# Attention prologue and first-super softmax maxima: last projection block split on TensorE and woven into the first max items, maxima of super 0 added by a matmul, leads and initial loads re-planned

A Trainium2 kernel in raw Bass, reviewed for correctness before it was run.

## The reference

~~~python
import numpy as np
import jax
import jax.numpy as jnp
def _softmax(x, axis=-1):
    return jax.nn.softmax(x, axis=axis)
def _gelu(x):
    return jax.nn.gelu(x, approximate=True)
def _silu(x):
    return jax.nn.silu(x)
def _sigmoid(x):
    return jax.nn.sigmoid(x)
def _layernorm(x, axis=-1, eps=1e-05):
    m = jnp.mean(x, axis=axis, keepdims=True)
    v = jnp.var(x, axis=axis, keepdims=True)
    return (x - m) / jnp.sqrt(v + eps)
def _scatter_add(tgt, idx, src, axis=0):
    return tgt.at[idx].add(src)
def _segment_sum(src, seg, n):
    return jax.ops.segment_sum(src, seg, n)
kernel_name = 'mk_seq_postln_d1_jaxref_r8_39c0b5'
def setup_inputs(seed: int=0):
    np.random.seed(seed)
    _w = jnp.asarray
    def _L0_attn_setup():
        import jax, jax.numpy as jnp
        import numpy as np
        from math import sqrt
        N_HEAD = 16
        W_SCALE = 0.02
        def _reference_tuple_inner(x, W_dq, W_uq, W_dkv, W_uk, W_uv, W_o):
            B, T, C = x.shape
            nh = N_HEAD
            hs = C // nh
            n_kvl = W_dkv.shape[0]
            k_eff = (W_dq.T @ W_uq.T @ W_uk).reshape(nh, hs, n_kvl)
            v_eff = jnp.transpose((W_uv.T @ W_o.T).reshape(n_kvl, nh, hs), (1, 0, 2))
            c_kv = x @ W_dkv.T
            q = x @ W_dq.T @ W_uq.T
            q = q.reshape(B, T, nh, hs)
            q_lat = jnp.einsum('bqhd,hdl->bhql', q, k_eff)
            attn = jnp.einsum('bhql,bkl->bhqk', q_lat, c_kv) / sqrt(hs)
            causal = jnp.tril(jnp.ones((T, T), dtype=bool))
            attn = jnp.where(causal[None, None], attn, -jnp.inf)
            attn = jax.nn.softmax(attn, axis=-1)
            y_lat = jnp.einsum('bhqk,bkl->bhql', attn, c_kv)
            y = jnp.einsum('bhql,hld->bqhd', y_lat, v_eff).reshape(B, T, C)
            return (y, c_kv)
        key = jax.random.key(seed)
        ks = jax.random.split(key, 7)
        B, T, C = (2, 256, 128)
        QL, KVL = (64, 64)
        return {'x': jax.random.normal(ks[0], (B, T, C), dtype=jnp.float32), 'W_dq': jax.random.normal(ks[1], (QL, C), dtype=jnp.float32) * W_SCALE, 'W_uq': jax.random.normal(ks[2], (C, QL), dtype=jnp.float32) * W_SCALE, 'W_dkv': jax.random.normal(ks[3], (KVL, C), dtype=jnp.float32) * W_SCALE, 'W_uk': jax.random.normal(ks[4], (C, KVL), dtype=jnp.float32) * W_SCALE, 'W_uv': jax.random.normal(ks[5], (C, KVL), dtype=jnp.float32) * W_SCALE, 'W_o': jax.random.normal(ks[6], (C, C), dtype=jnp.float32) * W_SCALE}
    _L0_attn_in = _L0_attn_setup()
    def _L0_ffn_setup():
        import jax, jax.numpy as jnp
        import numpy as np
        NUM_GROUPS = 2
        EXPERT_CAPACITY = 80
        NUM_SELECTED = 2
        key = jax.random.key(seed)
        k1, k2, k3, k4 = jax.random.split(key, 4)
        B, S, H, E, F = (4, 256, 128, 8, 512)
        return {'input_emb': jax.random.normal(k1, (B, S, H), dtype=jnp.float32), 'w_router': jax.random.normal(k2, (H, E), dtype=jnp.float32) * 0.02, 'wi': jax.random.normal(k3, (E, H, F), dtype=jnp.float32) * 0.02, 'wo': jax.random.normal(k4, (E, F, H), dtype=jnp.float32) * 0.02}
    _L0_ffn_in = _L0_ffn_setup()
    _d = {'L0_attn_x': _L0_attn_in['x'], 'L0_attn_W_dq': _L0_attn_in['W_dq'], 'L0_attn_W_uq': _L0_attn_in['W_uq'], 'L0_attn_W_dkv': _L0_attn_in['W_dkv'], 'L0_attn_W_uk': _L0_attn_in['W_uk'], 'L0_attn_W_uv': _L0_attn_in['W_uv'], 'L0_attn_W_o': _L0_attn_in['W_o'], 'L0_ffn_w_router': _L0_ffn_in['w_router'], 'L0_ffn_wi': _L0_ffn_in['wi'], 'L0_ffn_wo': _L0_ffn_in['wo']}
    _x0 = _d['L0_attn_x']
    _d['L0_attn_x'] = jax.random.normal(jax.random.fold_in(jax.random.key(seed), 1), (1, 2048, 128), dtype=_x0.dtype)
    del _x0
    return _d
def reference(L0_attn_x, L0_attn_W_dq, L0_attn_W_uq, L0_attn_W_dkv, L0_attn_W_uk, L0_attn_W_uv, L0_attn_W_o, L0_ffn_w_router, L0_ffn_wi, L0_ffn_wo):
    def _L0_attn_ref(x, W_dq, W_uq, W_dkv, W_uk, W_uv, W_o):
        import jax, jax.numpy as jnp
        import numpy as np
        from math import sqrt
        N_HEAD = 16
        W_SCALE = 0.02
        def _reference_tuple_inner(x, W_dq, W_uq, W_dkv, W_uk, W_uv, W_o):
            B, T, C = x.shape
            nh = N_HEAD
            hs = C // nh
            n_kvl = W_dkv.shape[0]
            k_eff = (W_dq.T @ W_uq.T @ W_uk).reshape(nh, hs, n_kvl)
            v_eff = jnp.transpose((W_uv.T @ W_o.T).reshape(n_kvl, nh, hs), (1, 0, 2))
            c_kv = x @ W_dkv.T
            q = x @ W_dq.T @ W_uq.T
            q = q.reshape(B, T, nh, hs)
            q_lat = jnp.einsum('bqhd,hdl->bhql', q, k_eff)
            attn = jnp.einsum('bhql,bkl->bhqk', q_lat, c_kv) / sqrt(hs)
            causal = jnp.tril(jnp.ones((T, T), dtype=bool))
            attn = jnp.where(causal[None, None], attn, -jnp.inf)
            attn = jax.nn.softmax(attn, axis=-1)
            y_lat = jnp.einsum('bhqk,bkl->bhql', attn, c_kv)
            y = jnp.einsum('bhql,hld->bqhd', y_lat, v_eff).reshape(B, T, C)
            return (y, c_kv)
        return _reference_tuple_inner(x, W_dq, W_uq, W_dkv, W_uk, W_uv, W_o)[0]
    def _L0_ffn_ref(input_emb, w_router, wi, wo):
        import jax, jax.numpy as jnp
        import numpy as np
        NUM_GROUPS = 2
        EXPERT_CAPACITY = 80
        NUM_SELECTED = 2
        B, S, H = input_emb.shape
        E = w_router.shape[1]
        G = NUM_GROUPS
        T = B * S // G
        C = EXPERT_CAPACITY
        K = NUM_SELECTED
        x = input_emb.reshape(G, T, H)
        router_logits = jnp.einsum('gth,he->gte', x.astype(jnp.float32), w_router.astype(jnp.float32))
        router_probs = jax.nn.softmax(router_logits, axis=-1)
        gate, idx = jax.lax.top_k(router_probs, K)
        mask = jax.nn.one_hot(idx, E, dtype=jnp.float32)
        mask_kt = jnp.swapaxes(mask, 1, 2).reshape(G, K * T, E)
        pos = jnp.cumsum(mask_kt, axis=1) * mask_kt - 1.0
        pos = jnp.swapaxes(pos.reshape(G, K, T, E), 1, 2)
        disp_k = jax.nn.one_hot(pos, C, dtype=jnp.float32) * mask[..., None]
        dispatch = disp_k.sum(axis=2)
        combine = jnp.einsum('gtk,gtkec->gtec', gate, disp_k)
        expert_in = jnp.einsum('gtec,gth->egch', dispatch, x)
        h = jax.nn.relu(jnp.einsum('egch,ehf->egcf', expert_in, wi))
        expert_out = jnp.einsum('egcf,efh->egch', h, wo)
        y = jnp.einsum('gtec,egch->gth', combine, expert_out)
        return y.reshape(B, S, H)
    x = L0_attn_x
    x = _layernorm(x + _L0_attn_ref(x, L0_attn_W_dq, L0_attn_W_uq, L0_attn_W_dkv, L0_attn_W_uk, L0_attn_W_uv, L0_attn_W_o), axis=-1)
    x = _layernorm(x + _L0_ffn_ref(x, L0_ffn_w_router, L0_ffn_wi, L0_ffn_wo), axis=-1)
    return x
_drawn_inputs = setup_inputs
def setup_inputs(seed=0):
    import zlib
    import numpy as np
    out = dict(_drawn_inputs(seed))
    spreads = {}
    factors = {'L0_attn_W_dq': 8.0,
     'L0_attn_W_uq': 8.0,
     'L0_attn_W_dkv': 8.0,
     'L0_attn_W_uk': 8.0,
     'L0_attn_W_uv': 8.0,
     'L0_attn_W_o': 8.0,
     'L0_ffn_w_router': 6.068,
     'L0_ffn_wi': 6.957,
     'L0_ffn_wo': 5.789}
    for name, (base, spread) in spreads.items():
        noise = np.random.default_rng([zlib.crc32(name.encode()), seed]).standard_normal(out[name].shape)
        drawn = base * np.exp(spread * noise) if base else spread * noise
        out[name] = jnp.asarray(drawn.astype(out[name].dtype))
    for name, factor in factors.items():
        out[name] = (out[name] * factor).astype(out[name].dtype)
    return out
~~~

## The kernel before

This version passed the check below.

Parts that the change does not touch are left out, as marked.

~~~python
from contextlib import ExitStack
import numpy as np
import concourse.bass as bass
from concourse import mybir
P = 128
T, C = 2048, 128
HEADS, HD = 16, 8
LAT = 64
QUERIES = 512
SUPERS = T // QUERIES
TILES = T // P
QT = QUERIES // P
HG = 4
GROUPS = HEADS // HG
UNITS = SUPERS * GROUPS
PARTS = 3
COPIES = (PARTS + 2, PARTS)
SPLITS = 3
STORES = (2, 1)
MROW = 126
VC = HD + 1
PRING = 12
SRING = 3
AHEAD = 1
EARLY = 16
LEAD = 5
ITEM_WORK = 2400
RUSH, RUSH_WORK = 20, 3000
LAG = 2
BIG = -1e38
EXPERTS, FF, CAP = 8, 512, 80
MOE_GROUPS = 2
MT = TILES // MOE_GROUPS
SLOTS = EXPERTS * CAP
ZERO_ROW = SLOTS
TRASH = SLOTS + 1
IN_ROWS = TRASH + 2 * MT * P
FC = FF // P
ST = SLOTS // P
PIECE = 2
PIECES = MT // PIECE
BLENDED = 2
BT = BLENDED * PIECE
EPS = 1e-5
F32, BF16, U32 = mybir.dt.float32, mybir.dt.bfloat16, mybir.dt.uint32
ALU = mybir.AluOpType
ACT = mybir.ActivationFunctionType
AX = mybir.AxisListType
def super_of(u):
    return u // GROUPS
def unit_steps(u):
    return QT * (super_of(u) + 1)
STEPS = [(u, j) for u in range(UNITS) for j in range(unit_steps(u))]
FIRST = [sum(unit_steps(v) for v in range(u)) for u in range(UNITS + 1)]
NSTEP = len(STEPS)
# ... lines 56 to 59 left out
def max_items(u):
    return [(qt, h, c) for qt in range(QT) for h in range(HG) for c in range(super_of(u) + 1)]
ITEMS_BEFORE = [0]
for _u in range(UNITS):
    ITEMS_BEFORE.append(ITEMS_BEFORE[-1] + len(max_items(_u)))
def max_step(u):
    return max(0, FIRST[u] - LEAD - 1)
def item_work(i):
    u, qt, _, c = ALL_ITEMS[i]
    return 60 + (QUERIES if c < super_of(u) else (qt + 1) * P)
def woven():
    per_step = [[] for _ in STEPS]
    i, b, work = len(ALL_ITEMS) - 1, FIRST[UNITS - 1], 0
# ... lines 73 to 83 left out
ALL_ITEMS = [(u, *it) for u in range(UNITS) for it in max_items(u)]
WOVEN = woven()
# ... lines 86 to 124 left out
SCHEDULE = schedule()
LAST = max(x[0] for x in SCHEDULE)
TASKS = [[x[1:] for x in SCHEDULE if x[0] == b] for b in range(LAST + 1)]
ORDERED = [x for b in TASKS for x in b]
ITEMS_AFTER = [ITEMS_BEFORE[AHEAD] + EARLY + sum(len(gap) for row in WOVEN[:b + 1] for gap in row) for b in range(NSTEP)]
FILLED = ("max_rows", "y_turn", "norm_out", "logits", "top2", "combine")
CONSUMER = {"max_turn": "scalar", "y_turn": "vector", "x1_turn": "scalar", "logits": "vector", "count": "vector",
            "in_turn": "scalar", "dispatch": "scalar", "gated_turn": "scalar", "blend": "vector", "expert_h": "scalar", "expert_o": "vector"}
TURNS = [x for x in ORDERED if x[0] in CONSUMER]
TURN = {x: n for n, x in enumerate(TURNS)}
TAIL_TURN = sum(1 for b in TASKS[:NSTEP + LAG] for x in b if x[0] in CONSUMER)
TAIL_BANKS = (7, 0, 1, 2, 3, 4, 5)
# ... lines 137 to 145 left out
def program(nc, x_d, wdq_d, wuq_d, wdkv_d, wuk_d, wuv_d, wo_d, router_d, wi_d, wo2_d, out_d):
    ctx = ExitStack()
    with ctx:
        def sb(name, shape, dt=F32):
            return ctx.enter_context(nc.sbuf_tensor(name, shape, dt))
        def sem(name):
            return ctx.enter_context(nc.semaphore(name))
        parts_d = [nc.dram_tensor(f"parts_{n}", (COPIES[i], C, T), BF16, kind="Internal").ap() for i, n in enumerate("kq")]
        exp_in_d = nc.dram_tensor("exp_in", (IN_ROWS, C), F32, kind="Internal").ap()
        exp_out_d = [nc.dram_tensor(f"exp_out_{g}", (SLOTS + 1, C), F32, kind="Internal").ap() for g in range(MOE_GROUPS)]
# ... lines 156 to 186 left out
        uq_uk, keffT, veff = early(8, LAT, LAT), early(9, LAT, C), early(10, LAT, C)
        qw, kw, vw = early(11, C, C), early(12, C, C), early(13, C, C)
        ident = sb("ident", [P, P])
        ident16 = sb("ident16", [P, P], BF16)
        ones16 = sb("ones16", [P, P], BF16)
        tri16 = sb("tri16", [P, P], BF16)
        later16 = sb("later16", [P, P], BF16)
        causal = sb("causal", [P, QUERIES])
        iota_e = sb("iota_e", [P, EXPERTS])
        trash1 = sb("trash1", [P, 2 * MT])
        unused = [sb(f"unused{i}", [P, QUERIES], BF16) for i in range(2)]
        part_max = [sb(f"part_max{i}", [P, QT * HG, SUPERS]) for i in range(2)]
        neg_max = sb("neg_max", [P, QT * HG])
        max16 = [sb(f"max16_{i}", [P, QT, 2, HG], BF16) for i in range(2)]
        maxT = [sb(f"maxT{i}", [2 * HG, QUERIES], BF16) for i in range(2)]
        recip = sb("recip", [P, HEADS, 1])
        res = sb("res", [P, QT, C])
        stats = sb("stats", [P, QT, 6])
        mv = sb("mv", [P, QT, 2])
        var = sb("var", [P, QT])
        lnv = sb("lnv", [P, QT])
# ... lines 208 to 223 left out
        over = sb("over", [P, 2 * MT])
        away = sb("away", [P, 2 * MT])
        slot_in = sb("slot_in", [P, 2 * MT], U32)
        slot_out = sb("slot_out", [P, 2 * MT], U32)
        einT = sb("einT", [P, SLOTS])
        x1T = einT[:, 0:QUERIES]
        hT = [sb(f"hT{i}", [P, FC, CAP]) for i in range(2)]
        back2 = sb("back2", [P, MT, C])
        ein = back2[:, 0:ST, :]
        scT = [ctx.enter_context(nc.psum_tensor(f"scT{i}", [P, QUERIES], F32)) for i in range(SRING)]
        sc = [ctx.enter_context(nc.psum_tensor(f"sc{i}", [P, QUERIES], F32)) for i in range(SRING)]
        acc = ctx.enter_context(nc.psum_tensor("acc", [P, QUERIES], F32))
        ms = ctx.enter_context(nc.psum_tensor("ms", [P, QUERIES], F32))
        BANKS = [t[:, :] for t in (*scT, *sc, acc, ms)]
        s_w = sem("s_w")
        s_router = sem("s_router")
        s_x = [sem(f"s_x{i}") for i in range(SUPERS)]
        s_ffw = sem("s_ffw")
        s_const = sem("s_const")
        s_const_v = sem("s_const_v")
        s_rows = sem("s_rows")
        q_rows = sem("q_rows")
        q_rows0 = sem("q_rows0")
        w_made = sem("w_made")
        w_kept = sem("w_kept")
        xT_made = sem("xT_made")
        xT_kept = sem("xT_kept")
# ... lines 251 to 294 left out
        def take_bank(eng, task):
            n = TURN[task]
            before = [m for m in range(n) if bank_of(m) == bank_of(n)]
            if before:
                eng.wait_ge(empty[CONSUMER[TURNS[before[-1]][0]]], emptied(before[-1]))
        def kq_banks(i):
            return (sc[0], sc[1]) if i % 2 == 0 else (acc, ms)
        def moe_rows(k):
            piece = k - PIECES * (MOE_GROUPS - 1)
            if 0 <= piece < BLENDED:
                return blended[:, piece * PIECE:(piece + 1) * PIECE, :]
            return x[:, k * PIECE:(k + 1) * PIECE, :]
        def token_rows(d, a, b):
            return d[a * P:b * P, :].rearrange("(n p) c -> p n c", p=P)
        block = ctx.enter_context(nc.Block())
        @block.sync
        def _(sp):
            for dst, src in ((wuq, wuq_d), (wuk, wuk_d), (wo, wo_d), (wdq, wdq_d), (wuv, wuv_d), (wdkv, wdkv_d)):
                sp.dma_start(dst, src).then_inc(s_w, 16)
            def clear_slots():
                sp.wait_ge(s_const, 3)
                sp.dma_start(exp_in_d[0:SLOTS, :].rearrange("(n p) c -> p n c", p=P),
                             causal[:, 0:C].unsqueeze(1).to_broadcast([P, ST, C])).then_inc(cleared, 16)
                for g in range(MOE_GROUPS):
                    sp.dma_start(exp_out_d[g][ZERO_ROW:ZERO_ROW + 1, :], causal[0:1, 0:C]).then_inc(cleared, 16)
            def store_parts(i, n):
                sp.wait_ge(kq_mid, 2 * i + n + 1)
                sp.wait_ge(kq_lo, 2 * i + n + 1)
                for first in range(0, COPIES[n], PARTS):
                    count = min(PARTS, COPIES[n] - first)
                    sp.dma_start(parts_d[n].rearrange("b c t -> c b t")[:, first:first + count, i * QUERIES:(i + 1) * QUERIES],
                                 split[2 * (i % SPLITS) + n][:, 0:count, :]).then_inc(parts_out[2 * (i % SPLITS) + n], 16)
            def load_products(n, a, b, done, heads=(0, HEADS)):
                lo, hi = heads
                rows = PARTS * HD
                all_rows = parts_d[n].rearrange("b (d h) t -> (b d) h t", h=HEADS)
                dst = kT[:, :, a * QUERIES:b * QUERIES] if n == 0 else qT[a % 2][:, :, :]
                for turn in range(PARTS):
                    first = turn * HD if n == 0 else 0
                    sp.dma_start(dst[turn * rows:(turn + 1) * rows, lo:hi, :],
                                 all_rows[first:first + rows, lo:hi, a * QUERIES:b * QUERIES]).then_inc(done, 16)
            for n in range(2):
                store_parts(0, n)
            for n in range(2):
                sp.wait_ge(*((s_rows, 1) if n == 0 else (q_rows0, 1)))
                sp.wait_ge(parts_out[n], 16 * STORES[n])
                load_products(n, 0, 1, kq_first[0], (0, HG))
            for n in range(2):
# ... lines 343 to 348 left out
            for n in range(2):
                sp.wait_ge(*((s_rows, 2) if n == 0 else (q_rows, 1)))
                sp.wait_ge(parts_out[2 + n], 16 * STORES[n])
                load_products(n, 1, 2, kq_in[1])
            sp.wait_ge(s_rows, SUPERS)
            for i in range(2, SUPERS):
                for n in range(2):
                    store_parts(i, n)
            clear_slots()
            for i in range(2, SUPERS):
                sp.wait_ge(parts_out[2 * (i % SPLITS)], 16 * STORES[0] * (i // SPLITS + 1))
                load_products(0, i, i + 1, kq_in[i])
            for b in range(LAST + 1):
                if b == FIRST[GROUPS]:
                    for i in range(SUPERS):
                        sp.wait_ge(parts_out[2 * (i % SPLITS) + 1], 16 * STORES[1] * (i // SPLITS + 1))
                    sp.wait_ge(v_made, SUPERS)
                    sp.dma_start(wi[:, :, :], wi_d.rearrange("e h f -> h e f")).then_inc(s_ffw, 16)
                    sp.dma_start(wo2[:, :, :, :], wo2_d.rearrange("e (f p) h -> p e f h", p=P)).then_inc(s_ffw, 16)
                for name, arg in TASKS[b]:
                    if name == "max_turn" and arg in (GROUPS + 1, 2 * GROUPS + 1):
                        s = super_of(arg) + 1
                        sp.wait_ge(scT_made, HG * FIRST[GROUPS * (s - 1)])
                        load_products(1, s, s + 1, kq_in[s])
                    if name == "expert_o" and arg[1] in (EXPERTS // 2 - 1, EXPERTS - 1):
                        g, e = arg
                        e0 = e + 1 - EXPERTS // 2
                        sp.wait_ge(o_kept, EXPERTS * g + e + 1)
                        sp.dma_start(exp_out_d[g][e0 * CAP:(e + 1) * CAP, :].rearrange("(e p) h -> p e h", p=CAP),
                                     x[0:CAP, g * MT + e0:g * MT + e + 1, :]).then_inc(o_out, 16)
                    if name == "slots" and arg < MOE_GROUPS - 1:
                        sp.wait_ge(scattered, 16 * 2 * MT)
                        sp.dma_start(ein, exp_in_d[0:SLOTS, :].rearrange("(n p) c -> p n c", p=P)).then_inc(ein_in, 16)
                    if name == "norm_out" and arg[0] == "moe":
                        k = arg[1]
                        sp.wait_ge(out_ready, k + 1)
                        sp.dma_start(token_rows(out_d, k * PIECE, (k + 1) * PIECE),
                                     moe_rows(k)).then_inc(s_out, 16)
            sp.wait_ge(s_out, 16 * PIECES * MOE_GROUPS)
        @block.gpsimd
        def _(pool):
            nc.gpsimd.memset(ident[:, :], 0.0).then_inc(s_const, 1)
            nc.gpsimd.memset(ones16[:, :], 1.0).then_inc(s_const, 1)
            nc.gpsimd.memset(causal[:, :], 0.0).then_inc(s_const, 1)
            pool.wait_ge(s_const, 3)
            nc.gpsimd.affine_select(out=ident[:, :], in_=ident[:, :], compare_op=ALU.not_equal, fill=1.0, base=0,
                                    pattern=[[-1, P]], channel_multiplier=1).then_inc(s_const, 1)
            pool.wait_ge(s_const, 4)
            nc.gpsimd.tensor_copy(ident16[:, :], ident[:, :]).then_inc(s_const, 1)
            nc.gpsimd.affine_select(out=tri16[:, :], in_=ones16[:, :], compare_op=ALU.is_ge, fill=0.0, base=0,
                                    pattern=[[1, P]], channel_multiplier=-1).then_inc(s_const, 1)
            nc.gpsimd.memset(later16[:, :], 0.0).then_inc(s_const, 1)
            pool.wait_ge(s_const, 7)
            nc.gpsimd.affine_select(out=later16[:, :], in_=later16[:, :], compare_op=ALU.is_ge, fill=BIG, base=0,
                                    pattern=[[1, P]], channel_multiplier=-1).then_inc(s_const, 1)
            tri = causal[:, QUERIES - P:QUERIES]
            nc.gpsimd.affine_select(out=tri, in_=tri, compare_op=ALU.is_ge, fill=BIG, base=0,
                                    pattern=[[-1, P]], channel_multiplier=1).then_inc(s_const, 1)
            one_pair = 0x3F803F80
            def fill_k(i):
                rows = kT[P // 2:P, :, i * QUERIES:(i + 1) * QUERIES].bitcast(U32)
                nc.gpsimd.memset(rows, one_pair).then_inc(s_rows, 1)
            pool.wait_ge(s_const, 9)
            fill_k(0)
            fill_k(1)
            nc.gpsimd.memset(qT[1][P // 2:P, :, :].bitcast(U32), 0).then_inc(q_rows, 1)
            for i in range(2, SUPERS):
                fill_k(i)
            pool.wait_ge(s_rows, SUPERS)
            pool.wait_ge(q_rows, 1)
            nc.gpsimd.iota(iota_e[:, :], [[1, EXPERTS]], base=0, channel_multiplier=0,
                           allow_small_or_imprecise_dtypes=True).then_inc(s_const, 1)
            nc.gpsimd.iota(trash1[:, :], [[P, 2 * MT]], base=TRASH + 1, channel_multiplier=1,
                           allow_small_or_imprecise_dtypes=True).then_inc(s_const, 1)
            def scatter(g):
                pool.wait_ge(slots_done, g + 1)
                pool.wait_ge(cleared, 16 * (1 + MOE_GROUPS))
                for n in range(2 * MT):
                    pool.indirect_dma_start(exp_in_d[:, :], bass.IndirectOffsetOnAxis(slot_in[:, n:n + 1], 0),
                                            x1[:, g * MT + n % MT, :], None).then_inc(scattered, 16)
            def gather(g):
                pool.wait_ge(o_out, 16 * 2 * (g + 1))
                if g:
                    pool.wait_ge(out_ready, PIECES * g)
                last = g == MOE_GROUPS - 1
                for i in range(BT if last else 0, MT):
# ... lines 435 to 439 left out
            for b in range(LAST + 1):
                for name, arg in TASKS[b]:
                    if name == "slots" and arg < MOE_GROUPS - 1:
                        scatter(arg)
                    if name == "norm_ln" and arg[0] == "attn" and arg[1] < SUPERS - 1:
                        k = arg[1]
                        pool.wait_ge(attn_kept, k + 1)
                        nc.gpsimd.tensor_tensor(res[:, :, :], res[:, :, :], x[:, k * QT:(k + 1) * QT, :], ALU.add).then_inc(summed, 1)
                    if name == "one_hot":
                        pool.wait_ge(scT_made, HG * NSTEP)
                        nc.gpsimd.iota(numbers, [[1, SLOTS]], base=1, channel_multiplier=0,
                                       allow_small_or_imprecise_dtypes=True).then_inc(numbered, 1)
                    if name == "send_back":
                        gather(arg)
        @block.scalar
        def _(act):
            for i in range(SUPERS):
                act.dma_start(x[:, i * QT:(i + 1) * QT, :], token_rows(x_d, i * QT, (i + 1) * QT)).then_inc(s_x[i], 16)
            act.dma_start(router[:, :], router_d).then_inc(s_router, 16)
            nc.scalar.preload_act_table_set("natural_log_exp_and_others")
            for i in range(SUPERS):
                for n in range(2):
                    k = 2 * i + n
                    act.wait_ge(kq_made, k + 1)
                    if i >= SPLITS:
                        act.wait_ge(parts_out[2 * (i % SPLITS) + n], 16 * STORES[n])
                    nc.scalar.activation(split[2 * (i % SPLITS) + n][:, 0, :], kq_banks(i)[n][:, :], ACT.Copy).then_inc(kq_hi, 1)
                for n in range(2):
                    k = 2 * i + n
                    act.wait_ge(kq_r1, k + 1)
                    nc.scalar.activation(split[2 * (i % SPLITS) + n][:, 1, :], rest[n], ACT.Copy).then_inc(kq_mid, 1)
                act.wait_ge(v_made, i + 1)
                act.wait_ge(s_const_v, 1)
                nc.scalar.activation(v[:, i * QT:(i + 1) * QT, :, 0:HD],
                                     scT[2][:, :].rearrange("p (n h d) -> p n h d", n=QT, h=HEADS), ACT.Copy).then_inc(v_kept, 1)
            def keep_maxT(u, bank):
                if u >= 2:
                    act.wait_ge(max_in[u % 2], 16 * (u // 2))
                nc.scalar.activation(maxT[u % 2][:, :], bank.bitcast(BF16)[0:2 * HG, 0:QUERIES], ACT.Copy).then_inc(maxT_kept, 1)
            def max_to_rows(u):
                act.wait_ge(maxT_kept, u + 1)
                g = u % GROUPS
                act.dma_start(qT[super_of(u) % 2][MROW:MROW + 2, g * HG:(g + 1) * HG, :], maxT[u % 2][:, :]).then_inc(max_in[u % 2], 16)
            for u in range(AHEAD):
                act.wait_ge(w_made, 4 + u)
                keep_maxT(u, ms[:, :])
                max_to_rows(u)
            def exps(b):
                u, j = STEPS[b]
                width = QUERIES - first_query(u, j)
                for n in range(HG * b, HG * b + HG):
                    act.wait_ge(scT_made, n + 1)
                    if n >= PRING:
                        act.wait_ge(pv_done, (n - PRING) // HG + 1)
                    nc.scalar.activation(probs[n % PRING][:, 0:width], scT[n % SRING][:, 0:width], ACT.Exp).then_inc(exp_done, 1)
            for b in range(LAST + 1):
                if b < NSTEP:
                    exps(b)
                for name, arg in TASKS[b]:
                    if name == "keep_y":
                        act.wait_ge(pv_done, FIRST[arg + 1])
                        if arg >= GROUPS:
                            act.wait_ge(turn_made, TURN[("y_turn", QT * super_of(arg) - 1)] + 1)
                        nc.scalar.activation(yT[arg % GROUPS][:, :], acc[:, :], ACT.Copy).then_inc(y_kept, 1)
                    if name == "max_turn":
                        act.wait_ge(turn_made, TURN[(name, arg)] + 1)
                        keep_maxT(arg, turn_bank((name, arg)))
                        max_to_rows(arg)
                        nc.scalar.sem_inc(empty["scalar"], 1)
                    if name == "norm_ln":
                        k = norm_count(arg)
                        act.wait_ge(var_ready, k)
                        nc.scalar.activation(lnv[:, :], var[:, :], ACT.Ln).then_inc(rs_ready, 1)
                        act.wait_ge(rs_ready, 2 * k - 1)
                        nc.scalar.activation(rs0[:, :], lnv[:, :], ACT.Exp, scale=-0.5).then_inc(rs_ready, 1)
                    if name == "x1_turn":
                        act.wait_ge(turn_made, TURN[(name, arg)] + 1)
                        if arg:
                            last = ("expert_h", (arg // 2 - 1, EXPERTS - 1)) if arg % 2 == 0 else ("logits", arg - 1)
                            act.wait_ge(turn_made, TURN[last] + 1)
                        nc.scalar.activation(x1T, turn_bank((name, arg)), ACT.Copy).then_inc(empty["scalar"], 1)
                    if name == "top2":
                        act.wait_ge(lgm_done, arg + 1)
                        nc.scalar.activation(ex[:, :, :], lgm[:, :, :], ACT.Exp).then_inc(ex_done, 1)
                    if name == "in_turn":
                        act.wait_ge(turn_made, TURN[(name, arg)] + 1)
                        act.wait_ge(turn_made, TURN[("logits", 2 * arg[0] + 1)] + 1)
                        n = (QT, 1)[arg[1]] * P
# ... lines 528 to 534 left out
                    if name == "gated_turn":
                        act.wait_ge(turn_made, TURN[(name, arg)] + 1)
                        nc.scalar.activation(gatedT[0:CAP, arg, :], turn_bank((name, arg))[0:CAP, 0:BT * P], ACT.Copy).then_inc(empty["scalar"], 1)
                    if name == "expert_h":
                        act.wait_ge(turn_made, TURN[(name, arg)] + 1)
                        if arg[0] * EXPERTS + arg[1] >= 2:
                            e = arg[0] * EXPERTS + arg[1] - 2
                            act.wait_ge(turn_made, TURN[("expert_o", (e // EXPERTS, e % EXPERTS))] + 1)
                        nc.scalar.activation(hT[arg[1] % 2][:, :, :], turn_bank((name, arg))[:, 0:FC * CAP].rearrange("p (f t) -> p f t", f=FC),
                                             ACT.Relu).then_inc(empty["scalar"], 1)
        @block.vector
        def _(dve):
# ... lines 547 to 552 left out
            def link(ins):
# ... lines 554 to 558 left out
                dve.wait_ge(chain, result)
            nc.vector.memset(v[:, :, :, HD:VC], 1.0).then_inc(s_const_v, 1)
            nc.vector.memset(qT[0][P // 2:P, :, :].bitcast(U32), 0).then_inc(q_rows0, 1)
            def by_value(w):
                return w.rearrange("p (h d) -> p d h", d=HD)
            dve.wait_ge(w_made, 1)
            nc.vector.tensor_copy(wuqT, sc[0][0:LAT, 0:C]).then_inc(w_kept, 1)
            nc.vector.tensor_copy(woT, sc[0][:, C:2 * C]).then_inc(w_kept, 1)
            nc.vector.tensor_copy(uq_uk, sc[1][0:LAT, 0:LAT]).then_inc(w_kept, 1)
            dve.wait_ge(w_made, 2)
            nc.vector.tensor_scalar(qw.rearrange("p (d h) -> p d h", h=HEADS), by_value(acc[:, 0:C]), float(HD) ** -0.5, None, ALU.mult).then_inc(w_kept, 1)
            nc.vector.tensor_copy(keffT, ms[0:LAT, 0:C]).then_inc(w_kept, 1)
            nc.vector.tensor_copy(veff, ms[0:LAT, C:2 * C]).then_inc(w_kept, 1)
            dve.wait_ge(w_made, 3)
            nc.vector.tensor_copy(kw.rearrange("p (d h) -> p d h", h=HEADS), by_value(sc[2][:, 0:C])).then_inc(w_kept, 1)
            nc.vector.tensor_copy(vw, sc[2][:, C:2 * C]).then_inc(w_kept, 1)
            def keep_xT(i):
                dve.wait_ge(xT_made, i + 1)
                nc.vector.tensor_copy(xT[:, i * QUERIES:(i + 1) * QUERIES], scT[i % 2][:, :]).then_inc(xT_kept, 1)
            keep_xT(0)
            for i in range(SUPERS):
                if i + 1 < SUPERS:
                    keep_xT(i + 1)
                parts = split[2 * (i % SPLITS):2 * (i % SPLITS) + 2]
                for n in range(2):
                    dve.wait_ge(kq_hi, 2 * i + n + 1)
                    if i:
                        dve.wait_ge(kq_lo, 2 * (i - 1) + n + 1)
                    nc.vector.tensor_tensor(rest[n], kq_banks(i)[n][:, :], parts[n][:, 0, :], ALU.subtract).then_inc(kq_r1, 1)
                for n in range(2):
                    dve.wait_ge(kq_mid, 2 * i + n + 1)
                    nc.vector.tensor_tensor(parts[n][:, 2, :], rest[n], parts[n][:, 1, :], ALU.subtract).then_inc(kq_lo, 1)
            dve.wait_ge(kq_r1, 2 * SUPERS)
            nc.vector.memset(acc[:, :], 0.0).then_inc(s_const_v, 1)
            def row_max(i):
                u, qt, h, c = ALL_ITEMS[i]
                dve.wait_ge(sc_made, i + 1)
                dst = part_max[u % 2][:, qt * HG + h, c:c + 1]
                if c < super_of(u):
                    nc.vector.tensor_reduce(dst, sc[i % SRING][:, :], AX.X, ALU.max).then_inc(sc_used, 1)
                else:
                    w = (qt + 1) * P
                    if i >= 2:
                        dve.wait_ge(sc_used, i - 1)
                    nc.vector.tensor_tensor_reduce(unused[i % 2][:, 0:w], sc[i % SRING][:, 0:w], causal[:, QUERIES - w:QUERIES], 1.0, 3 * BIG,
                                                   ALU.add, ALU.max, dst).then_inc(sc_used, 1)
            def max_rows(u):
                dve.wait_ge(sc_used, ITEMS_BEFORE[u + 1])
                if u >= 2:
                    if u < 2 + AHEAD:
                        dve.wait_ge(w_made, 4 + u - 2)
                    else:
                        dve.wait_ge(turn_made, TURN[("max_turn", u - 2)] + 1)
# ... lines 612 to 614 left out
                link(nc.vector.tensor_copy(m[:, :, 0, :], nm))
                nc.vector.tensor_tensor(m[:, :, 1, :], nm, m[:, :, 0, :], ALU.subtract).then_inc(max_done, 1)
            dve.wait_ge(s_const, 11)
            for u in range(AHEAD):
                for i in range(ITEMS_BEFORE[u], ITEMS_BEFORE[u + 1]):
                    row_max(i)
                max_rows(u)
            for _ in range(EARLY):
                next_item()
            def moments(rows, n):
                for q in range(n):
                    ins = nc.vector.bn_stats(stats[:, q, :], rows[:, q, :])
                link(ins)
                for q in range(n):
                    ins = nc.vector.bn_aggr(mv[:, q, :], stats[:, q, :])
                link(ins)
            def y_turn(tile):
# ... lines 632 to 637 left out
                nc.vector.tensor_tensor(r.rearrange("p (h d) -> p h d", h=HEADS), bank[:, :, 0:HD],
                                        recip[:, :, :].to_broadcast([P, HEADS, HD]), ALU.mult).then_inc(chain, 1)
                dve.wait_ge(chain, made[0])
                nc.vector.sem_inc(empty["vector"], 1)
                if q == QT - 1:
                    nc.vector.sem_inc(attn_kept, 1)
            def norm_out(kind, k):
# ... lines 645 to 652 left out
                if (kind, k) == ("attn", 0):
                    for n in range(2):
                        dve.wait_ge(parts_out[2 * (SPLITS - 1) + n], 16 * STORES[n])
                for q in range(tiles):
                    if kind == "attn":
# ... lines 658 to 661 left out
                    if q == tiles - 1:
                        ins.then_inc(x1_done if kind == "attn" else out_ready, 1)
            def highest(s):
                tiles = range((s % 2) * QT, (s % 2 + 1) * QT)
# ... lines 666 to 788 left out
        def _(pe):
            pe.wait_ge(s_const, 4)
            pe.wait_ge(s_w, 16 * 6)
            nc.tensor.transpose(sc[0][0:LAT, 0:C], wuq, ident[:, :])
            nc.tensor.transpose(sc[0][:, C:2 * C], wo, ident[:, :])
            nc.tensor.matmul(sc[1][0:LAT, 0:LAT], wuq, wuk, start=True, stop=True).then_inc(w_made, 1)
            def turn_x(i):
                pe.wait_ge(s_x[i], 16)
                if i >= 2:
                    pe.wait_ge(xT_kept, i - 1)
                for q in range(QT):
                    ins = nc.tensor.transpose(scT[i % 2][:, q * P:(q + 1) * P], x[:, i * QT + q, :], ident[:, :])
# ... lines 801 to 804 left out
            nc.tensor.matmul(ms[0:LAT, 0:C], uq_uk, wdq, start=True, stop=True)
            nc.tensor.matmul(ms[0:LAT, C:2 * C], wuv, woT, start=True, stop=True).then_inc(w_made, 1)
            turn_x(1)
            pe.wait_ge(w_kept, 6)
            nc.tensor.matmul(sc[2][:, 0:C], wdkv, keffT, start=True, stop=True)
            nc.tensor.matmul(sc[2][:, C:2 * C], wdkv, veff, start=True, stop=True).then_inc(w_made, 1)
            pe.wait_ge(w_kept, 8)
            for i in range(SUPERS):
                pe.wait_ge(xT_kept, i + 1)
                xt = xT[:, i * QUERIES:(i + 1) * QUERIES]
                for n, w in enumerate((kw, qw)):
                    if i >= 2:
                        pe.wait_ge(kq_r1, 2 * (i - 2) + n + 1)
                    nc.tensor.matmul(kq_banks(i)[n][:, :], w, xt, start=True, stop=True).then_inc(kq_made, 1)
                if i:
                    pe.wait_ge(v_kept, i)
                for q in range(QT):
                    ins = nc.tensor.matmul(scT[2][:, q * P:(q + 1) * P], xT[:, (i * QT + q) * P:(i * QT + q + 1) * P], vw,
                                           start=True, stop=True)
                ins.then_inc(v_made, 1)
                if i + 2 < SUPERS:
                    turn_x(i + 2)
            def scores_for_max(i):
                u, qt, h, c = ALL_ITEMS[i]
                s, head = super_of(u), u % GROUPS * HG + h
                if i == ITEMS_BEFORE[u] and s == 0:
                    pe.wait_ge(kq_first[u], 16 * 2 * PARTS)
                if i == ITEMS_BEFORE[u] and s and u == s * GROUPS:
                    pe.wait_ge(kq_in[s], 16 * 2 * PARTS)
                if i >= SRING:
                    pe.wait_ge(sc_used, i - SRING + 1)
                w = QUERIES if c < s else (qt + 1) * P
                nc.tensor.matmul(sc[i % SRING][:, 0:w], qT[s % 2][0:MROW, head, qt * P:(qt + 1) * P],
                                 kT[0:MROW, head, c * QUERIES:c * QUERIES + w], start=True, stop=True).then_inc(sc_made, 1)
            def turn_max(u, bank):
                pe.wait_ge(max_done, u + 1)
                for q in range(QT):
                    ins = nc.tensor.transpose(bank.bitcast(BF16)[0:2 * HG, q * P:(q + 1) * P],
                                              max16[u % 2][:, q, :, :].rearrange("p a h -> p (a h)"), ident16[:, :])
                return ins
            def scores(b, h):
                u, j = STEPS[b]
                s, off = super_of(u), first_query(u, j)
                if j == 0 and h == 0:
                    pe.wait_ge(max_in[u % 2], 16 * (u // 2 + 1))
                n = HG * b + h
                if n >= SRING:
                    pe.wait_ge(exp_done, n - SRING + 1)
                head = u % GROUPS * HG + h
                ins = nc.tensor.matmul(scT[n % SRING][:, 0:QUERIES - off], kT[:, head, j * P:(j + 1) * P],
                                       qT[s % 2][:, head, off:QUERIES], start=True, stop=True, skip_group_check=True)
                if is_diagonal(u, j):
                    ins = nc.tensor.matmul(scT[n % SRING][:, 0:P], ident16[:, :], later16[:, :], start=False, stop=True,
                                           skip_group_check=True)
                ins.then_inc(scT_made, 1)
            def attn_v(b):
                u, j = STEPS[b]
                off = first_query(u, j)
                pe.wait_ge(exp_done, HG * (b + 1))
                if j == 0 and u:
                    pe.wait_ge(y_kept, u)
                for h in range(HG):
                    head = u % GROUPS * HG + h
                    ins = nc.tensor.matmul(acc[32 * h:32 * h + VC, off:QUERIES], v[:, j, head, :],
                                           probs[(HG * b + h) % PRING][:, 0:QUERIES - off],
                                           start=(j == 0), stop=(j == unit_steps(u) - 1), skip_group_check=True)
                ins.then_inc(pv_done, 1)
            pe.wait_ge(kq_r1, 2 * SUPERS - 2)
            pe.wait_ge(s_const, 9)
            for u in range(AHEAD):
                for i in range(ITEMS_BEFORE[u], ITEMS_BEFORE[u + 1]):
                    scores_for_max(i)
                if u:
                    pe.wait_ge(maxT_kept, u)
                else:
                    pe.wait_ge(kq_r1, 2 * SUPERS)
                turn_max(u, ms[:, :]).then_inc(w_made, 1)
            for i in range(ITEMS_BEFORE[AHEAD], ITEMS_BEFORE[AHEAD] + EARLY):
                scores_for_max(i)
            pe.wait_ge(v_kept, SUPERS)
            pe.wait_ge(s_const_v, 2)
            pe.wait_ge(maxT_kept, AHEAD)
            def task(name, arg):
                t = (name, arg)
                if name not in CONSUMER:
                    return
                take_bank(pe, t)
                bank = turn_bank(t)
                if name == "max_turn":
                    ins = turn_max(arg, bank)
                if name == "y_turn":
                    s, q = divmod(arg, QT)
                    pe.wait_ge(y_kept, GROUPS * (s + 1))
                    for g in range(GROUPS):
                        ins = nc.tensor.transpose(bank[:, g * P:(g + 1) * P], yT[g][:, q * P:(q + 1) * P], ident[:, :])
# ... lines 900 to 972 left out
NAMES = ["L0_attn_x", "L0_attn_W_dq", "L0_attn_W_uq", "L0_attn_W_dkv", "L0_attn_W_uk", "L0_attn_W_uv", "L0_attn_W_o",
         "L0_ffn_w_router", "L0_ffn_wi", "L0_ffn_wo"]
def kernel(**inputs):
# ... lines 976 to 979 left out
    for name in NAMES:
# ... lines 981 to 984 left out
        args.append(nc.dram_tensor(f"in_{name}", a.shape, mybir.dt.from_np(a.dtype), kind="ExternalInput").ap())
    out = nc.dram_tensor("out_y", (T, C), F32, kind="ExternalOutput").ap()
# ... lines 987 to 990 left out
~~~

## The change

The change shortens the start of the kernel. The projections of the last 512 tokens, and their split into three bf16 parts, move in between the first score-for-max matmuls; TensorE subtracts the parts already taken by accumulating a product with a negated identity in PSUM. For super 0 the negated row maxima no longer travel by DMA into rows 126 and 127 of `qT`: a selector `pick16` times `maxT` adds them to the scores in PSUM. With that DMA gone, the leads for the early units shrink and `EARLY` drops to 0, while the initial loads are divided between the sync and scalar queues.

~~~diff
--- before.py
+++ after.py
@@ -21,12 +21,12 @@
 VC = HD + 1
 PRING = 12
 SRING = 3
 AHEAD = 1
-EARLY = 16
-LEAD = 5
+EARLY = 0
+LEADS = [2] * GROUPS + [3] + [5] * (UNITS - GROUPS - 1)
 ITEM_WORK = 2400
-RUSH, RUSH_WORK = 20, 3000
+RUSH, RUSH_WORK = 20, 3300
 LAG = 2
 BIG = -1e38
 EXPERTS, FF, CAP = 8, 512, 80
 MOE_GROUPS = 2
@@ -62,9 +62,11 @@
 ITEMS_BEFORE = [0]
 for _u in range(UNITS):
     ITEMS_BEFORE.append(ITEMS_BEFORE[-1] + len(max_items(_u)))
 def max_step(u):
-    return max(0, FIRST[u] - LEAD - 1)
+    return max(0, FIRST[u] - LEADS[u] - 1)
+def rows_sent(u):
+    return max(0, len(range(u % 2, u + 1, 2)) - len(range(u % 2, GROUPS, 2)))
 def item_work(i):
     u, qt, _, c = ALL_ITEMS[i]
     return 60 + (QUERIES if c < super_of(u) else (qt + 1) * P)
 def woven():
@@ -189,17 +191,18 @@
         ident = sb("ident", [P, P])
         ident16 = sb("ident16", [P, P], BF16)
         ones16 = sb("ones16", [P, P], BF16)
         tri16 = sb("tri16", [P, P], BF16)
+        minus16 = sb("minus16", [P, P], BF16)
         later16 = sb("later16", [P, P], BF16)
         causal = sb("causal", [P, QUERIES])
         iota_e = sb("iota_e", [P, EXPERTS])
         trash1 = sb("trash1", [P, 2 * MT])
         unused = [sb(f"unused{i}", [P, QUERIES], BF16) for i in range(2)]
         part_max = [sb(f"part_max{i}", [P, QT * HG, SUPERS]) for i in range(2)]
         neg_max = sb("neg_max", [P, QT * HG])
         max16 = [sb(f"max16_{i}", [P, QT, 2, HG], BF16) for i in range(2)]
-        maxT = [sb(f"maxT{i}", [2 * HG, QUERIES], BF16) for i in range(2)]
+        maxT = [sb(f"maxT{i}", [P, QUERIES], BF16) for i in range(2)]
         recip = sb("recip", [P, HEADS, 1])
         res = sb("res", [P, QT, C])
         stats = sb("stats", [P, QT, 6])
         mv = sb("mv", [P, QT, 2])
@@ -226,8 +229,9 @@
         slot_in = sb("slot_in", [P, 2 * MT], U32)
         slot_out = sb("slot_out", [P, 2 * MT], U32)
         einT = sb("einT", [P, SLOTS])
         x1T = einT[:, 0:QUERIES]
+        pick16 = einT[:, 0:HG * P // 2].bitcast(BF16).rearrange("p (h k) -> p h k", h=HG)
         hT = [sb(f"hT{i}", [P, FC, CAP]) for i in range(2)]
         back2 = sb("back2", [P, MT, C])
         ein = back2[:, 0:ST, :]
         scT = [ctx.enter_context(nc.psum_tensor(f"scT{i}", [P, QUERIES], F32)) for i in range(SRING)]
@@ -240,8 +244,12 @@
         s_x = [sem(f"s_x{i}") for i in range(SUPERS)]
         s_ffw = sem("s_ffw")
         s_const = sem("s_const")
         s_const_v = sem("s_const_v")
+        picked = sem("picked")
+        less_hi = sem("less_hi")
+        less_mid = sem("less_mid")
+        lo_last = sem("lo_last")
         s_rows = sem("s_rows")
         q_rows = sem("q_rows")
         q_rows0 = sem("q_rows0")
         w_made = sem("w_made")
@@ -297,8 +305,10 @@
             before = [m for m in range(n) if bank_of(m) == bank_of(n)]
             if before:
                 eng.wait_ge(empty[CONSUMER[TURNS[before[-1]][0]]], emptied(before[-1]))
         def kq_banks(i):
+            if i == SUPERS - 1:
+                return (acc, scT[0])
             return (sc[0], sc[1]) if i % 2 == 0 else (acc, ms)
         def moe_rows(k):
             piece = k - PIECES * (MOE_GROUPS - 1)
             if 0 <= piece < BLENDED:
@@ -308,19 +318,21 @@
             return d[a * P:b * P, :].rearrange("(n p) c -> p n c", p=P)
         block = ctx.enter_context(nc.Block())
         @block.sync
         def _(sp):
-            for dst, src in ((wuq, wuq_d), (wuk, wuk_d), (wo, wo_d), (wdq, wdq_d), (wuv, wuv_d), (wdkv, wdkv_d)):
+            for dst, src in ((wuq, wuq_d), (wdq, wdq_d), (wdkv, wdkv_d)):
                 sp.dma_start(dst, src).then_inc(s_w, 16)
+            for i in range(0, SUPERS, 2):
+                sp.dma_start(x[:, i * QT:(i + 1) * QT, :], token_rows(x_d, i * QT, (i + 1) * QT)).then_inc(s_x[i], 16)
             def clear_slots():
                 sp.wait_ge(s_const, 3)
                 sp.dma_start(exp_in_d[0:SLOTS, :].rearrange("(n p) c -> p n c", p=P),
                              causal[:, 0:C].unsqueeze(1).to_broadcast([P, ST, C])).then_inc(cleared, 16)
                 for g in range(MOE_GROUPS):
                     sp.dma_start(exp_out_d[g][ZERO_ROW:ZERO_ROW + 1, :], causal[0:1, 0:C]).then_inc(cleared, 16)
             def store_parts(i, n):
                 sp.wait_ge(kq_mid, 2 * i + n + 1)
-                sp.wait_ge(kq_lo, 2 * i + n + 1)
+                sp.wait_ge(*((kq_lo, 2 * i + n + 1) if i < SUPERS - 1 else (lo_last, n + 1)))
                 for first in range(0, COPIES[n], PARTS):
                     count = min(PARTS, COPIES[n] - first)
                     sp.dma_start(parts_d[n].rearrange("b c t -> c b t")[:, first:first + count, i * QUERIES:(i + 1) * QUERIES],
                                  split[2 * (i % SPLITS) + n][:, 0:count, :]).then_inc(parts_out[2 * (i % SPLITS) + n], 16)
@@ -400,8 +412,15 @@
             nc.gpsimd.memset(later16[:, :], 0.0).then_inc(s_const, 1)
             pool.wait_ge(s_const, 7)
             nc.gpsimd.affine_select(out=later16[:, :], in_=later16[:, :], compare_op=ALU.is_ge, fill=BIG, base=0,
                                     pattern=[[1, P]], channel_multiplier=-1).then_inc(s_const, 1)
+            nc.gpsimd.tensor_scalar(minus16[:, :], ident16[:, :], -1.0, None, ALU.mult).then_inc(picked, 1)
+            nc.gpsimd.memset(pick16, 0.0).then_inc(picked, 1)
+            for m in maxT:
+                nc.gpsimd.memset(m[:, :], 0.0).then_inc(picked, 1)
+            pool.wait_ge(picked, 4)
+            nc.gpsimd.tensor_tensor(pick16[0:2 * HG, :, :], ident16[0:2 * HG, 0:HG].unsqueeze(2).to_broadcast([2 * HG, HG, P]),
+                                    ident16[0:2 * HG, HG:2 * HG].unsqueeze(2).to_broadcast([2 * HG, HG, P]), ALU.add).then_inc(picked, 1)
             tri = causal[:, QUERIES - P:QUERIES]
             nc.gpsimd.affine_select(out=tri, in_=tri, compare_op=ALU.is_ge, fill=BIG, base=0,
                                     pattern=[[-1, P]], channel_multiplier=1).then_inc(s_const, 1)
             one_pair = 0x3F803F80
@@ -452,35 +471,45 @@
                     if name == "send_back":
                         gather(arg)
         @block.scalar
         def _(act):
-            for i in range(SUPERS):
+            for dst, src in ((wo, wo_d), (wuk, wuk_d), (wuv, wuv_d)):
+                act.dma_start(dst, src).then_inc(s_w, 16)
+            for i in range(1, SUPERS, 2):
                 act.dma_start(x[:, i * QT:(i + 1) * QT, :], token_rows(x_d, i * QT, (i + 1) * QT)).then_inc(s_x[i], 16)
             act.dma_start(router[:, :], router_d).then_inc(s_router, 16)
             nc.scalar.preload_act_table_set("natural_log_exp_and_others")
             for i in range(SUPERS):
+                last = i == SUPERS - 1
                 for n in range(2):
                     k = 2 * i + n
                     act.wait_ge(kq_made, k + 1)
                     if i >= SPLITS:
                         act.wait_ge(parts_out[2 * (i % SPLITS) + n], 16 * STORES[n])
                     nc.scalar.activation(split[2 * (i % SPLITS) + n][:, 0, :], kq_banks(i)[n][:, :], ACT.Copy).then_inc(kq_hi, 1)
                 for n in range(2):
                     k = 2 * i + n
-                    act.wait_ge(kq_r1, k + 1)
-                    nc.scalar.activation(split[2 * (i % SPLITS) + n][:, 1, :], rest[n], ACT.Copy).then_inc(kq_mid, 1)
+                    act.wait_ge(*((less_hi, n + 1) if last else (kq_r1, k + 1)))
+                    nc.scalar.activation(split[2 * (i % SPLITS) + n][:, 1, :], kq_banks(i)[n][:, :] if last else rest[n], ACT.Copy).then_inc(kq_mid, 1)
+                for n in range(2 if last else 0):
+                    act.wait_ge(less_mid, n + 1)
+                    nc.scalar.activation(split[2 * (i % SPLITS) + n][:, 2, :], kq_banks(i)[n][:, :], ACT.Copy).then_inc(lo_last, 1)
                 act.wait_ge(v_made, i + 1)
                 act.wait_ge(s_const_v, 1)
                 nc.scalar.activation(v[:, i * QT:(i + 1) * QT, :, 0:HD],
                                      scT[2][:, :].rearrange("p (n h d) -> p n h d", n=QT, h=HEADS), ACT.Copy).then_inc(v_kept, 1)
             def keep_maxT(u, bank):
-                if u >= 2:
-                    act.wait_ge(max_in[u % 2], 16 * (u // 2))
-                nc.scalar.activation(maxT[u % 2][:, :], bank.bitcast(BF16)[0:2 * HG, 0:QUERIES], ACT.Copy).then_inc(maxT_kept, 1)
+                if 2 <= u < GROUPS + 2:
+                    act.wait_ge(scT_made, HG * FIRST[u - 1])
+                elif u >= 2:
+                    act.wait_ge(max_in[u % 2], 16 * rows_sent(u - 2))
+                nc.scalar.activation(maxT[u % 2][0:2 * HG, :], bank.bitcast(BF16)[0:2 * HG, 0:QUERIES], ACT.Copy).then_inc(maxT_kept, 1)
             def max_to_rows(u):
+                if super_of(u) == 0:
+                    return
                 act.wait_ge(maxT_kept, u + 1)
                 g = u % GROUPS
-                act.dma_start(qT[super_of(u) % 2][MROW:MROW + 2, g * HG:(g + 1) * HG, :], maxT[u % 2][:, :]).then_inc(max_in[u % 2], 16)
+                act.dma_start(qT[super_of(u) % 2][MROW:MROW + 2, g * HG:(g + 1) * HG, :], maxT[u % 2][0:2 * HG, :]).then_inc(max_in[u % 2], 16)
             for u in range(AHEAD):
                 act.wait_ge(w_made, 4 + u)
                 keep_maxT(u, ms[:, :])
                 max_to_rows(u)
@@ -575,11 +604,10 @@
             def keep_xT(i):
                 dve.wait_ge(xT_made, i + 1)
                 nc.vector.tensor_copy(xT[:, i * QUERIES:(i + 1) * QUERIES], scT[i % 2][:, :]).then_inc(xT_kept, 1)
             keep_xT(0)
-            for i in range(SUPERS):
-                if i + 1 < SUPERS:
-                    keep_xT(i + 1)
+            for i in range(SUPERS - 1):
+                keep_xT(i + 1)
                 parts = split[2 * (i % SPLITS):2 * (i % SPLITS) + 2]
                 for n in range(2):
                     dve.wait_ge(kq_hi, 2 * i + n + 1)
                     if i:
@@ -587,10 +615,8 @@
                     nc.vector.tensor_tensor(rest[n], kq_banks(i)[n][:, :], parts[n][:, 0, :], ALU.subtract).then_inc(kq_r1, 1)
                 for n in range(2):
                     dve.wait_ge(kq_mid, 2 * i + n + 1)
                     nc.vector.tensor_tensor(parts[n][:, 2, :], rest[n], parts[n][:, 1, :], ALU.subtract).then_inc(kq_lo, 1)
-            dve.wait_ge(kq_r1, 2 * SUPERS)
-            nc.vector.memset(acc[:, :], 0.0).then_inc(s_const_v, 1)
             def row_max(i):
                 u, qt, h, c = ALL_ITEMS[i]
                 dve.wait_ge(sc_made, i + 1)
                 dst = part_max[u % 2][:, qt * HG + h, c:c + 1]
@@ -618,8 +644,10 @@
             for u in range(AHEAD):
                 for i in range(ITEMS_BEFORE[u], ITEMS_BEFORE[u + 1]):
                     row_max(i)
                 max_rows(u)
+            dve.wait_ge(lo_last, 1)
+            nc.vector.memset(acc[:, :], 0.0).then_inc(s_const_v, 1)
             for _ in range(EARLY):
                 next_item()
             def moments(rows, n):
                 for q in range(n):
@@ -808,21 +836,28 @@
             pe.wait_ge(w_kept, 6)
             nc.tensor.matmul(sc[2][:, 0:C], wdkv, keffT, start=True, stop=True)
             nc.tensor.matmul(sc[2][:, C:2 * C], wdkv, veff, start=True, stop=True).then_inc(w_made, 1)
             pe.wait_ge(w_kept, 8)
-            for i in range(SUPERS):
-                pe.wait_ge(xT_kept, i + 1)
-                xt = xT[:, i * QUERIES:(i + 1) * QUERIES]
-                for n, w in enumerate((kw, qw)):
-                    if i >= 2:
-                        pe.wait_ge(kq_r1, 2 * (i - 2) + n + 1)
-                    nc.tensor.matmul(kq_banks(i)[n][:, :], w, xt, start=True, stop=True).then_inc(kq_made, 1)
+            def project(i, n):
+                nc.tensor.matmul(kq_banks(i)[n][:, :], (kw, qw)[n], xT[:, i * QUERIES:(i + 1) * QUERIES], start=True, stop=True).then_inc(kq_made, 1)
+            def values(i):
                 if i:
                     pe.wait_ge(v_kept, i)
                 for q in range(QT):
                     ins = nc.tensor.matmul(scT[2][:, q * P:(q + 1) * P], xT[:, (i * QT + q) * P:(i * QT + q + 1) * P], vw,
                                            start=True, stop=True)
                 ins.then_inc(v_made, 1)
+            def subtract(n, part, kept, done):
+                pe.wait_ge(kept, 2 * (SUPERS - 1) + n + 1)
+                nc.tensor.matmul(kq_banks(SUPERS - 1)[n][:, :], minus16[:, :], split[2 * ((SUPERS - 1) % SPLITS) + n][:, part, :],
+                                 start=False, stop=True, skip_group_check=True).then_inc(done, 1)
+            for i in range(SUPERS - 1):
+                pe.wait_ge(xT_kept, i + 1)
+                for n in range(2):
+                    if i >= 2:
+                        pe.wait_ge(kq_r1, 2 * (i - 2) + n + 1)
+                    project(i, n)
+                values(i)
                 if i + 2 < SUPERS:
                     turn_x(i + 2)
             def scores_for_max(i):
                 u, qt, h, c = ALL_ITEMS[i]
@@ -845,15 +880,21 @@
             def scores(b, h):
                 u, j = STEPS[b]
                 s, off = super_of(u), first_query(u, j)
                 if j == 0 and h == 0:
-                    pe.wait_ge(max_in[u % 2], 16 * (u // 2 + 1))
+                    if s:
+                        pe.wait_ge(max_in[u % 2], 16 * rows_sent(u))
+                    else:
+                        pe.wait_ge(maxT_kept, u + 1)
                 n = HG * b + h
                 if n >= SRING:
                     pe.wait_ge(exp_done, n - SRING + 1)
                 head = u % GROUPS * HG + h
                 ins = nc.tensor.matmul(scT[n % SRING][:, 0:QUERIES - off], kT[:, head, j * P:(j + 1) * P],
                                        qT[s % 2][:, head, off:QUERIES], start=True, stop=True, skip_group_check=True)
+                if s == 0:
+                    nc.tensor.matmul(scT[n % SRING][:, 0:QUERIES - off], pick16[:, h, :], maxT[u % 2][:, off:QUERIES],
+                                     start=False, stop=True, skip_group_check=True)
                 if is_diagonal(u, j):
                     ins = nc.tensor.matmul(scT[n % SRING][:, 0:P], ident16[:, :], later16[:, :], start=False, stop=True,
                                            skip_group_check=True)
                 ins.then_inc(scT_made, 1)
@@ -870,20 +911,37 @@
                                            start=(j == 0), stop=(j == unit_steps(u) - 1), skip_group_check=True)
                 ins.then_inc(pv_done, 1)
             pe.wait_ge(kq_r1, 2 * SUPERS - 2)
             pe.wait_ge(s_const, 9)
-            for u in range(AHEAD):
-                for i in range(ITEMS_BEFORE[u], ITEMS_BEFORE[u + 1]):
-                    scores_for_max(i)
-                if u:
-                    pe.wait_ge(maxT_kept, u)
-                else:
-                    pe.wait_ge(kq_r1, 2 * SUPERS)
-                turn_max(u, ms[:, :]).then_inc(w_made, 1)
+            pe.wait_ge(picked, 5)
+            pe.wait_ge(xT_kept, SUPERS)
+            scores_for_max(0)
+            scores_for_max(1)
+            project(SUPERS - 1, 0)
+            scores_for_max(2)
+            scores_for_max(3)
+            project(SUPERS - 1, 1)
+            scores_for_max(4)
+            scores_for_max(5)
+            subtract(0, 0, kq_hi, less_hi)
+            scores_for_max(6)
+            scores_for_max(7)
+            subtract(1, 0, kq_hi, less_hi)
+            values(SUPERS - 1)
+            scores_for_max(8)
+            scores_for_max(9)
+            subtract(0, 1, kq_mid, less_mid)
+            scores_for_max(10)
+            scores_for_max(11)
+            subtract(1, 1, kq_mid, less_mid)
+            for i in range(12, ITEMS_BEFORE[AHEAD]):
+                scores_for_max(i)
+            turn_max(0, ms[:, :]).then_inc(w_made, 1)
             for i in range(ITEMS_BEFORE[AHEAD], ITEMS_BEFORE[AHEAD] + EARLY):
                 scores_for_max(i)
             pe.wait_ge(v_kept, SUPERS)
             pe.wait_ge(s_const_v, 2)
+            pe.wait_ge(lo_last, 2)
             pe.wait_ge(maxT_kept, AHEAD)
             def task(name, arg):
                 t = (name, arg)
                 if name not in CONSUMER:
~~~

## The check

The check is the build for the chip, then a run in the instruction-level simulator with its race detector on. The run must end, and the outputs must be finite and agree with the reference within bounds. The ways it can end:

A. it passes
B. a data race: two accesses to the same memory (SBUF, PSUM or DRAM) that nothing orders, a PSUM bank conflict among them
C. a semaphore race: a wait that different increments can meet, or an increment or clear that is not ordered with a wait and can change what the wait sees
D. deadlock or hang: instructions wait on each other for ever, whether the build finds the cycle, the simulator stops, or the run times out
E. NaN or inf turns up in an output or on the way
F. wrong values: finite, but they differ from the reference by more than the check allows
G. a read of memory that was never written or still holds another tile's data, or an access out of bounds
H. the build refuses the kernel: no space, an operand or instruction that the hardware rules do not allow, or a check of the builder such as low-precision accumulation
I. the chip stops the program with an error

## The review, before the run

**Last block, banks.** `kq_banks(3)` is `(acc, scT[0])`.
- The last readers of `acc` before it are the i=1 split, covered by `pe.wait_ge(kq_r1, 2 * SUPERS - 2)`. DVE now makes exactly 6 of these increments, and no visible wait asks for 8.
- `scT[0]` last held transposed x for block 2, covered by `pe.wait_ge(xT_kept, SUPERS)`. `keep_xT` still runs 4 times.
- `sc[0]` and `sc[1]` held block 2 and are free at `kq_r1` 6.
- `ms` is free at the same count, so dropping the old wait for 8 before `turn_max` is sound.

**Subtract chain.**
- `kq_made` reaches 7 and 8, and ACT makes `kq_hi` 7 and 8.
- `subtract(n, 0)` waits for 7+n, and ACT waits `less_hi` n+1 before the mid part.
- `subtract(n, 1)` waits `kq_mid` 7+n, and ACT waits `less_mid` n+1 before `lo_last`.
- PE therefore never writes a bank that ACT still reads.
- `project` uses start=True over the full width, so the written bits are set and the bf16 products accumulate. Subtracting hi and then mid in fp32 is exact.

**Cycles in the new PE order.**
- DVE runs `row_max` 0..15 and `max_rows(0)` before it waits `lo_last` 1, so the PE's `sc_used` waits can be met.
- `values(3)` needs `v_kept` 3, which ACT makes before block 3.
- `turn_max(0)` needs `max_done` 1, made before the `acc` memset.
- No cycle was found.

**Reuse of `acc` and `scT`.**
- The memset of `acc` follows `lo_last` 1, and PE waits `s_const_v` 2 before `attn_v`.
- The first main-loop scores into `scT[0]`, `scT[1]` and `scT[2]` follow `lo_last` 2, `xT_kept` 4 and `v_kept` 4.

**Split buffers.**
- Block 3 reuses `split[0]` and `split[1]`, and ACT waits for the block 0 stores.
- The store of block 3 waits `kq_mid` and `lo_last` n+1.
- The load of `wi` still follows `v_made` 4 and the stores. Those come after all reads of the projection weights, `xT` and the parts.

**Maxima of super 0.**
- `pick16[p, h, :]` is 1 at p=h and p=4+h. That matches the `(a h)` row order of `maxT`.
- Rows 8 to 127 of both are zeroed, and PE waits `picked` 5: 1 + 1 + 2 + 1.
- Rows 126 and 127 of `qT[0]` stay zero from DVE's memset, so nothing is added twice.
- The pick matmul is not assigned to `ins`. In super 0 all four key tiles of a unit contain a diagonal block, so `later16` follows and carries `scT_made`.

**`maxT` reuse.**
- Units 2 to 5 wait `scT_made` 16, 32, 48 and 64, the end of unit u-2.
- With the new leads `max_step` is 5, 9, 12 and 18, at or past the needed steps 4, 8, 12 and 16. ACT does not block PE.
- `rows_sent` gives 1 for units 4 and 5, 3 for unit 8 and 5 for unit 12. These match the DMAs really issued.

**`pick16` inside `einT`.** The first `x1T` write waits on a transpose that follows all of super 0's scores in PE order.

**Item weaving.** Unit 1 needs 6080 of work in steps 0 and 1. Packed backwards that is 3176 and 2904, both under 3300. Units u and u+2 share `part_max`, and their items stay well apart.

**Loads.** `s_w` totals 96 over two queues and is waited on only in full. Each `s_x[i]` gets one DMA.

**Build.** `minus16` adds 256 bytes per partition. `maxT` costs no more, because a tensor with few partitions already reserves its bytes on all of them. The SBUF total is not visible.

**Least trusted.** The offset between `max_step(u)` and the `max_turn` task is not shown. With a lead of 2 it must leave `max_turn` before step `FIRST[u]`, or `pe.wait_ge(maxT_kept, u + 1)` would block for ever. The name and the -1 in `max_step` suggest one step, which fits.

Chances: A 80%, B 4%, C 2%, D 6%, E 1%, F 2%, G 1%, H 3%, I 1%.

Forecast: A.

## The result

The version passed the check. It also gave the right result on a Trainium2 chip.

## Which parts matter

Each of these was run through the same check:

- the change without its part at lines 312 to 456 (from `for dst, src in ((wuq, wuq_d), (wuk, wuk_d), (wo, wo_d), (wdq, wdq_d),`) of the kernel before: deadlocked ("DeadlockException: Deadlock detected! / simulate(): machine quiescent with 11 timeline(s) still parked — deadlock: /   core 0 I-119: parked on SemWait { wait: SyncWait { sync_type: semaphore, id: 123, ant_name: Some("kq_mid"), wait_mode: sem_ge_imm, wait_value: Some(7), wait_reg: None }, receive_overhead_ns: 0 }")
- the change without its part at lines 461 to 581 (from `for n in range(2):`) of the kernel before: was refused by the build ("AssertionError: activation partition size mismatch: AP[0] has 128 partitions, AP[1] has 8 partitions /   line 1038, in kernel: program(nc, *args, out) /   line 473, in program: @block.scalar")

## Why

**Where the last block sits in PSUM.** `kq_banks(3)` returns `(acc, scT[0])`.
- `acc` was last read for block 1, and `scT[0]` last held the transposed x of block 2.
- Before `project(SUPERS - 1, 0)`, PE waits `pe.wait_ge(kq_r1, 2 * SUPERS - 2)` and `pe.wait_ge(xT_kept, SUPERS)`.
- DVE's shortened loop makes exactly 6 `kq_r1`, and `keep_xT` still runs 4 times. A wait left at `2 * SUPERS`, as the old code had on DVE and PE, would ask for 8 and never end (not run).

**The split on PE.** PE and ACT alternate on each bank.
- The order is `kq_made`, `kq_hi`, `less_hi`, `kq_mid`, `less_mid`, `lo_last`. PE therefore never accumulates into a bank while ACT reads it.
- `project` uses `start=True` over the whole width, so the `start=False` products with `minus16` add to its result.
- Multiplying a bf16 part by -1 and subtracting in fp32 leaves the same remainder that DVE used to compute.

**Progress.** DVE runs all of unit 0's `row_max`, then `max_rows(0)`, and only then `dve.wait_ge(lo_last, 1)`.
- Suppose that wait and the memset had stayed ahead of `row_max`. DVE would wait for `lo_last`.
- PE would stand at `scores_for_max(3)`, waiting for `sc_used` 1, which comes before `subtract(0, 0, ...)` in its code. ACT would wait for `kq_made` 8, since `project(SUPERS - 1, 1)` also comes after `scores_for_max(3)`. That is a cycle (not run).
- As written, `acc` is cleared after its third part is copied, and PE waits `s_const_v` 2 before `attn_v`.

**The run without lines 312 to 456.** It deadlocked.
- That part holds GpSimd's increments of `picked` and sync's switch to `lo_last`.
- In PE's code, `pe.wait_ge(picked, 5)` stands before `project(SUPERS - 1, 0)`, so block 3 is never projected. ACT stays at `kq_made` 7, and `kq_mid` stays at 6.
- The message shows a waiter on `kq_mid` 7. PE's own wait for that value comes after `picked`, so by code order the waiter is sync's `store_parts(3, 0)`.
- Sync's old `kq_lo` 7 would also be out of reach, since DVE now makes 6. The run does not separate the two.

**The maxima of super 0.**
- `pick16` is 1 at rows h and 4+h, which matches the `(a h)` order of `maxT`. Rows 8 to 127 of both are zeroed, and `picked` reaches 1 + 1 + 2 + 1 = 5.
- The first write of `maxT[0]` by ACT follows `w_made` 4, which PE makes after `picked` 5. The memset is thus ordered before it.
- Rows 126 and 127 of `qT[0]` stay zero, so no maximum is counted twice.
- The run without lines 461 to 581 was refused by the build, because the old copy writes all 128 rows of the new `maxT` from 8 rows of PSUM. It says nothing of the waits in that part.

**Reuse of `maxT`.**
- Units 2 to 5 wait `scT_made` 16, 32, 48 and 64, the end of the scores of unit u-2. A wait on `max_in` there would count DMAs that super 0 no longer issues.
- From unit 6 on, `rows_sent` counts only the DMAs really issued.

**Pacing.** Unit 1 has 6080 of item work. With two steps, one step must hold more than 3000, so a limit of 3000 would not fit it. `woven` is mostly left out, so how a misfit would show is not known.

**Not settled.** No run isolates the `lo_last` 2 wait, the new leads or the placing of `pick16` in `einT`.

## On a chip

A simulator pass leaves open whether the accumulation bits and PSUM banks behave the same on silicon: by the Trainium skill's page "PSUM — Partial Sum Buffer", the chip does not guard the accumulation rules, and a bank collision on it raises an error and can give wrong data. Here the version also gave the right result on a Trainium2 chip, so for this kernel the question is answered as far as that run goes.

## The review in hindsight

The forecast was right. The deciding step was the cycle check: "DVE runs `row_max` 0..15 and `max_rows(0)` before it waits `lo_last` 1, so the PE's `sc_used` waits can be met." Together with the counts of 6 for `kq_r1` and 5 for `picked`, it closed the likeliest way to fail.

The run without lines 312 to 456 fits this reading: once `picked` and the switch to `lo_last` are missing, the machine stands still. The partition mismatch in the other run comes from the widened `maxT`; the review treated that tensor's row order, its zeroed rows, its space and its reuse, but not the width of ACT's copy into it.

The place it trusted least, the offset between `max_step` and the `max_turn` task, lies in lines left out. The pass shows that the offset holds but not by what margin.

## What to carry to other kernels

When work moves from one engine to another, recount every semaphore the old engine raised and look for each wait that still asks for the old total; here a partly applied change deadlocked. When independent work is woven into a ring of buffers, place every engine's waits in code order and check that the consumer of the ring does not wait on something its producer issues later. When a tensor is widened so that a matmul can read all partitions, slice every older access to it, and check that the added rows are written before the matmul reads them; here the build refused an ACT copy whose partition counts differed.
